# A change to a kernel

A Trainium2 kernel in raw Bass. Each change is traced through the code before it is run; then its result is given, and at the end why.

## The inputs

From the reference program:

~~~python
kernel_name = 'mk_perceiver_d1_seqx_r4_e1e522'
~~~

The reference program's inputs, by name, type and shape:

~~~text
x: float32 [64, 64, 256]
ctx_768: float32 [64, 256, 192]
L0_xattn_Wv: float32 [128, 256]
L0_xattn_bv: float32 [128]
L0_xattn_Wt: float32 [128, 192]
L0_xattn_bt: float32 [128]
L0_attn_wq: float32 [256, 256]
L0_attn_bq: float32 [256]
L0_attn_wk: float32 [256, 256]
L0_attn_bk: float32 [256]
L0_attn_wv: float32 [256, 256]
L0_attn_bv: float32 [256]
L0_attn_wo: float32 [256, 256]
L0_attn_bo: float32 [256]
L0_ffn_router_w: float32 [256, 14]
L0_ffn_w1: float32 [14, 256, 512]
L0_ffn_b1: float32 [14, 512]
L0_ffn_w2: float32 [14, 512, 256]
L0_ffn_b2: float32 [14, 256]
~~~

## The kernel

This version passes the check below. Parts that the changes do not touch are left out, as marked.

~~~python
from contextlib import ExitStack
import numpy as np
import concourse.bass as bass
from concourse import mybir
F32 = mybir.dt.float32
BF16 = mybir.dt.bfloat16
U32 = mybir.dt.uint32
I32 = mybir.dt.int32
ALU = mybir.AluOpType
ACT = mybir.ActivationFunctionType
AX = mybir.AxisListType
P = 128
B, S, D = 64, 64, 256
SC, DC, H = 256, 192, 128
NH, HD = 16, 16
E, F = 14, 512
NTOK = B * S
NT = NTOK // P
# ... lines 19 to 23 left out
HC = P // HD
NPAIR = NH // 2
RG = P // 2
HG = RG // HD
VW = 2 * (HD + 1)
# ... lines 29 to 32 left out
REGION = NTOK + P
PAD0 = 8
REC = 264
R_RSTD, R_MEAN, R_VAR, R_PROB, R_TOK = D, D + 1, D + 2, D + 3, D + 4
NOWHERE = 1 << 20
LN_EPS, ATT_EPS, COS_EPS = 1e-5, 1e-8, 1e-8
ZEROED, CONSTS = 4, 12
LO, HI = 8, 28
RING, RLO, RHI = 8, 12, 28
RESTS = 12
TURN = 4
GROUP = 4
# ... lines 45 to 50 left out
def need(engine, semaphore, value, most=None):
    if isinstance(value, int):
        if value <= 0:
            return
        if most is not None:
            value = min(value, most)
    engine.wait_ge(semaphore, value)
def run_steps(engine, step, first, last, lo=LO, hi=HI, turn=TURN):
    for i in range(first, lo):
# ... lines 60 to 65 left out
def live(t):
    return not isinstance(t, int) or 0 <= t < NT
def paired(t):
    return not isinstance(t, int) or 0 <= t < NB
def run_slots(engine, step, first, last, used_tab, begin=0):
    run_steps(engine, lambda i, k: step(i, k, (0, EVEN)), begin, EVEN + last, HEAD + 1, EVEN - 4, RECS)
    used = engine.value_load(used_tab[0:1, 0:1], min_val=0, max_val=NSLOT)
    with engine.If(used > EVEN):
        for i in range(EVEN + first, NSLOT + last):
# ... lines 75 to 77 left out
def arrivals(t, slot, ring, each):
    if isinstance(t, int):
        return each * (t // ring + 1)
    return (t - slot) * (each // ring) + each
def build(nc, x, ctxT, wvT, wtT, xb, wqT, wkT, avT, woT, bq, bk, bv, bo, boc, woN, routerT, w1, w2, b1T, b2, out):
    routed = nc.dram_tensor("routed", ((E + 1) * REGION, REC), F32).ap()
    ctx = ExitStack()
    with ctx:
        def sb(name, shape, dtype=F32):
            return ctx.enter_context(nc.sbuf_tensor(name, shape, dtype))
        def sem(name):
            return ctx.enter_context(nc.semaphore(name))
# ... lines 90 to 142 left out
        vd = arena[:, 8192:8192 + 4 * NPAIR * VW].rearrange("p (s b n j) -> p s b n j", s=2, b=2, n=NPAIR)
# ... lines 144 to 155 left out
        xn = sb("xn", [P, 2, D])
        xnT = sb("xnT", [P, 2, D])
        stats = sb("stats", [P, 2, 6])
        mv = sb("mv", [P, 2, 2, 2])
        mean = sb("mean", [P, NT])
        vareps = sb("vareps", [P, NT])
        rstd = sb("rstd", [P, NT])
# ... lines 163 to 170 stand in the diff
        rsum = sb("rsum", [P, NH])
        o_n = sb("o_n", [P, D])
        ov = sb("ov", [P, D])
        dot = sb("dot", [P, NH])
        coef = sb("coef", [P, NH])
        along = sb("along", [P, D])
        o_f = sb("o_f", [P, 2, D])
# ... lines 178 to 180 left out
        rec = sb("rec", [P, RING, REC])
# ... lines 182 to 191 left out
        lcs = sb("lcs", [P, GROUP, E])
        expl = sb("expl", [P, GROUP, E])
        lsum = sb("lsum", [P, GROUP])
        ranked = sb("ranked", [P, GROUP, E])
        rank = sb("rank", [P, GROUP])
        posf = sb("posf", [P, GROUP])
        pos = sb("pos", [P, RING, 1], U32)
# ... lines 199 to 218 left out
            return psum[:, n * 512:n * 512 + width]
        fold = bank(1)[:, 400:400 + 4 * E].rearrange("p (n e) -> p n e", e=E)
        def turn_bank(t):
            return bank(5 if isinstance(t, int) and t < 2 else 1, D)
        def hid_bank(p):
            return bank(4 * (1 - p))
        def t_bank(p, b):
# ... lines 226 to 232 stand in the diff
        y_out = [sem(f"y_out{n}") for n in range(4)]
        names = """
            first_made
            mask_made wv_in wt_in xb_in ctx_head_in consts_in zeroed consts_made vd_ones w2_in b2_in pads_out
# ... lines 237 to 243 stand in the diff
            lmax_ok lc_ok cand_ok arg_ok onehot_ok rank_psum ranked_ok rank_ok esum_ok earlier_ok
            lcs_ok expl_ok lsum_ok prob_ok token_ok
            posf_ok pos_ok head_psum head_ok count_psum plan columns_ok rows_psum plan_ok
            g_token g_xg g_xT_psum g_xT g_hT_psum g_hT g_y_psum g_ysum g_y
        """.split()
        s = {n: sem(n) for n in names}
        block = ctx.enter_context(nc.Block())
        @block.sync
        def _(sp):
# ... lines 253 to 256 left out
            def load_x(i, k):
                need(sp, x_in[k], arrivals(i - 4, k, 4, 16))
                sp.dma_start(tok[:, bass.ds(i * 2 * D, 2 * D)].rearrange("p (j d) -> p j d", j=2),
                             x[bass.ds(i * 2 * P, 2 * P), :].rearrange("(j p) d -> p j d", j=2)).then_inc(x_in[k], 16)
            def load_tokens(i, k):
                if isinstance(i, int) and i == 6:
                    for to, source in rest:
                        sp.dma_start(to, source).then_inc(s["consts_in"], 16)
                if isinstance(i, int) and i == 0:
                    load_x(0, 0)
                    sp.dma_start(ctx_in_sb[:, 0, 0:2 * SC], ctxT[0, :, 0:2 * SC]).then_inc(s["ctx_head_in"], 16)
                    load_x(1, 1)
                    sp.dma_start(ctx_in_sb[:, 0, 2 * SC:CW], ctxT[0, :, 2 * SC:CW]).then_inc(ctx_in[0], 16)
                else:
                    need(sp, s["t_psum"], i - 3)
                    sp.dma_start(ctx_in_sb[:, k], ctxT[bass.ds(i, 1)].rearrange("o p j -> (o p) j"))\
# ... lines 273 to 275 left out
            run_steps(sp, load_tokens, 0, NB, 8, 12)
            sp.wait_ge(s["consts_made"], CONSTS)
            sp.dma_start(routed.rearrange("(e r) c -> r e c", r=REGION)[0:P],
                         pad_rec[:, :].unsqueeze(1).broadcast_to([P, E + 1, REC])).then_inc(s["pads_out"], 16)
            sp.wait_ge(s["zeroed"], ZEROED)
            def attention_moves(i, k):
                p = k % 2
                if isinstance(i, int) and i == LO - 1:
                    sp.wait_ge(s["cos_sbuf"], NB)
                if live(i):
                    need(sp, s["s_psum"], i - 1)
                if isinstance(i, int) and i >= LO + W2N:
                    sp.wait_ge(s["x3_ok"], E)
                    for e in range(2 * (i - LO - W2N), min(2 * (i - LO - W2N) + 2, E)):
                        sp.dma_start(b2_s[:, e * D:(e + 1) * D], b2[e:e + 1, :].broadcast_to([P, D]))\
                            .then_inc(s["b2_in"], 16)
# ... lines 292 to 303 stand in the diff
                    for r in range(RING):
                        sp.wait_ge(rec_out[r], arrivals(NT - RING + r, r, RING, 16))
                e = sp.value_load(expert_tab[0:1, bass.ds(i, 1)], min_val=0, max_val=E - 1)
                at = sp.value_load(base_tab[0:1, bass.ds(i, 1)], min_val=0, max_val=E * REGION)
                def load_record():
                    need(sp, s["g_y"], i - RECS + 1)
                    need(sp, s["g_token"], i - RECS + 1)
                    sp.dma_start(slot_rec[:, k, :], routed[bass.ds(at, P), :]).then_inc(rec_in[k], 16)
                def load_w1():
                    need(sp, s["g_hT_psum"], i - 3)
                    sp.dma_start(w1_s[:, k % 4, :], w1[bass.ds(e, 1)].rearrange("o p j -> (o p) j"))\
# ... lines 315 to 321 left out
                if isinstance(i, int) and i == part[1] - 1:
                    for t in range(i - 3, i + 1):
                        sp.wait_ge(y_out[t % 4], arrivals(t, t % 4, 4, 16))
            run_steps(sp, attention_moves, 0, NT - 1, LO, LO + W2N)
            sp.wait_ge(s["head_ok"], 2)
            sp.wait_ge(s["pads_out"], 16)
            for r in range(RING):
                sp.wait_ge(rec_out[r], arrivals(HEADT - RING + r, r, RING, 16))
            load_slot(0, 0, (0, EVEN))
            attention_moves(NT - 1, (NT - 1) % TURN)
            run_slots(sp, load_slot, 0, 0, used_tab, 1)
        @block.gpsimd
        def _(pool):
# ... lines 335 to 339 left out
            def later_consts(i):
                if 4 <= i < 6:
                    half = 2 * NPAIR * VW
                    pool.memset(arena[:, 8192 + (i - 4) * half:8192 + (i - 3) * half], 0.0).then_inc(s["zeroed"], 1)
                    pool.memset((rec, pad_rec)[i - 4][:], 0.0).then_inc(s["zeroed"], 1)
                elif i == 6:
                    for tile, value in ((before16, 1.0), (zero_u, 0), (ones16, 1.0), (earlier, 1.0)):
                        pool.memset(tile[:], value).then_inc(s["consts_made"], 1)
                    pool.wait_ge(s["consts_made"], 4)
# ... lines 349 to 354 stand in the diff
                    pool.affine_select(out=head_of[:, :, :], in_=head_of[:, :, :], compare_op=ALU.is_gt, fill=0.0, base=1,
                                       pattern=[[-HD, HG], [-RG, 2]], channel_multiplier=1).then_inc(s["mask_made"], 1)
                    pool.wait_ge(s["mask_made"], 2)
                    pool.affine_select(out=head_of[:, :, :], in_=head_of[:, :, :], compare_op=ALU.is_gt, fill=0.0, base=HD,
                                       pattern=[[HD, HG], [RG, 2]], channel_multiplier=-1).then_inc(s["mask_made"], 1)
                    pool.wait_ge(s["mask_made"], 3)
                    pool.tensor_tensor(head_mask[:, :], head_of[:, :, 0], head_of[:, :, 1], ALU.add)\
                        .then_inc(s["mask_made"], 1)
                elif i == 7:
                    for tile, step, base, row in ((iota_e, 1, -E, 0), (region0, REGION, -P, 0), (slot_no, 0, -HEAD, 1),
# ... lines 365 to 370 left out
            def context_step(j, k):
                n, p, q = j + 4, k % 2, k % 2
                if paired(n):
                    need(pool, s["a_stats"], n + 1)
                    pool.tensor_tensor(pair_vareps[:, p], pair_mv[:, p, :, 1], eps[:, :].broadcast_to([P, 2]), ALU.add)\
# ... lines 376 to 381 left out
                if paired(b):
                    pair = bass.ds(b * 2, 2)
                    need(pool, s["stats_ok"], b + 1)
                    pool.tensor_tensor(vareps[:, pair], mv[:, 1 - p, :, 1], eps[:, :].broadcast_to([P, 2]), ALU.add)\
# ... lines 386 to 391 left out
                    pool.tensor_tensor(std[:, pair], vareps[:, pair], rstd[:, pair], ALU.mult).then_inc(s["std_ok"], 1)
                if paired(j):
                    need(pool, s["cos_sbuf"], j + 1)
                    both = tok[:, bass.ds(j * 2 * D, 2 * D)]
                    pool.tensor_tensor(both, both, cos[:, q, :], ALU.add).then_inc(s["tok_sum"], 1)
                if isinstance(j, int) and -2 <= j < 6:
                    later_consts(j + 2)
            def attention_step(i, k):
# ... lines 400 to 403 left out
                def settled(x, r):
                    grouped = x + GROUP - r % GROUP
                    need(pool, s["pos_ok"], grouped)
                    need(pool, s["prob_ok"], grouped)
                    need(pool, s["token_ok"], grouped)
                    need(pool, s["rstd3_ok"], grouped)
                def send(x, r):
                    if isinstance(x, int):
# ... lines 412 to 419 stand in the diff
                if live(y):
                    need(pool, s["coef_ok"], y + 1)
                    v_y = v_s[:, (k - 3) % 4, :].rearrange("p (h d) -> p h d", h=NH)
                    pool.tensor_tensor(along[:, :].rearrange("p (h d) -> p h d", h=NH), v_y,
                                       coef[:, :].unsqueeze(2).broadcast_to([P, NH, HD]), ALU.mult)\
                        .then_inc(s["along_ok"], 1)
                if live(w) and k % GROUP == GROUP - 1:
                    r = slice((k - 7) % RING, (k - 7) % RING + GROUP)
                    need(pool, s["stats3_ok"], w + 1)
                    pool.tensor_tensor(vareps3[:, :], rec[:, r, R_VAR], eps[:, :].broadcast_to([P, GROUP]), ALU.add)\
                        .then_inc(s["vareps3_ok"], GROUP)
                    pool.tensor_copy(rec[:, r, R_TOK].bitcast(U32), token_ids[:, bass.ds(w - 3, GROUP)])\
                        .then_inc(s["token_ok"], GROUP)
# ... lines 433 to 438 stand in the diff
                for x in sent:
# ... lines 440 to 447 stand in the diff
            pool.wait_ge(s["consts_made"], CONSTS)
            attention_step(0, 0)
            context_step(NB - 1, NB - 1)
            attention_step(1, 1)
            context_step(NB, NB)
            run_steps(pool, attention_step, 2, NT + 2, RLO, RHI, RING)
            def expert_step(i, k, part):
# ... lines 455 to 458 left out
                if within(t, part):
                    need(pool, rec_in[n], arrivals(t, n, RECS, 16))
                    if not isinstance(t, int) or t >= 4:
                        need(pool, y_out[r], arrivals(t - 4, r, 4, 16))
                    pool.tensor_tensor(token_of[:, r, :], slot_rec[:, n, R_TOK:R_TOK + 1].bitcast(U32), zero_u[:, :],
                                       ALU.add).then_inc(s["g_token"], 1)
                if not within(i, part):
                    return
                if isinstance(i, int) and i == HEAD:
                    for n in range(HEAD - 3, HEAD):
                        pool.wait_ge(y_out[n % 4], arrivals(n, n % 4, 4, 16))
# ... lines 470 to 475 left out
            send = attention_step(NT + 2, 2)
            for x in range(HEADT, HEADT + 3):
                send(x, x % RING)
            slot_step(0)
            send(HEADT + 3, (HEADT + 3) % RING)
            slot_step(1)
            attention_step(NT + 3, 3)
            slot_step(2)
            for x in range(NT - GROUP, NT - 2):
                send(x, x % RING)
            slot_step(3)
            for x in range(NT - 2, NT):
                send(x, x % RING)
            run_slots(pool, expert_step, -1, 0, used_tab, 4)
        @block.vector
        def _(dve):
            dve.wait_ge(s["first_made"], 5)
            def ones_of_values():
                dve.wait_ge(s["zeroed"], ZEROED)
                for q in range(2):
                    for b in range(2):
                        dve.memset(vd[0:S, q, b, :, HD:HD + 1], 1.0).then_inc(s["vd_ones"], 1)
                        dve.memset(vd[S:P, q, b, :, VW - 1:VW], 1.0).then_inc(s["vd_ones"], 1)
                dve.memset(ends[:, :, :], 0.0).then_inc(s["vd_ones"], 1)
            def context_step(j, k):
                v, t, n = j + 1, j + 3, j + 4
                p, q = (k + 1) % 2, k % 2
                def normalise():
                    need(dve, s["a_rstd"], t + 1)
                    need(dve, s["a_xT_psum"], t - 1)
                    for h in range(2):
                        made = dve.tensor_scalar(pair_xn[:, p, h * D:(h + 1) * D], rows(t * 2 + h), pair_mv[:, p, h, 0:1],
                                                 pair_rstd[:, p, h:h + 1], ALU.subtract, ALU.mult)
# ... lines 509 to 512 left out
                if paired(n):
                    need(dve, x_in[k], arrivals(n, k, 4, 16))
# ... lines 515 to 531 left out
                if paired(j):
# ... lines 533 to 535 left out
                    for h in range(2):
                        kept = dve.tensor_scalar(norm[:, q, h * SC:(h + 1) * SC], bank(2)[:, h * SC:(h + 1) * SC],
                                                 vnorm[:, q, h:h + 1], COS_EPS ** 2, ALU.mult, ALU.max)
# ... lines 539 to 551 left out
                if isinstance(v, int) and v == NB - 3:
                    dve.wait_ge(s["consts_in"], 16 * RESTS)
                    dve.wait_ge(s["csum_psum"], 1)
                    dve.scalar_tensor_tensor(av_s[:, :, D:DX], fold[:, 0:1, :].broadcast_to([P, KC, E]), -1.0 / D,
                                             rt_s[:, :, :], ALU.mult, ALU.add).then_inc(s["centre_ok"], 1)
                    dve.wait_ge(s["centre_ok"], 1)
                    dve.tensor_tensor(bor_s[:, :, :], av_s[:, :, D:DX],
                                      boc_s[:, :].unsqueeze(2).broadcast_to([P, KC, E]), ALU.mult).then_inc(s["bor_ok"], 1)
                if isinstance(v, int) and v == NB - 2:
                    dve.wait_ge(s["fold_psum"], 1)
                    dve.tensor_copy(wo_s[:, :, D:DX], fold[:, 1:1 + KC, :]).then_inc(s["fold_ok"], 1)
                    dve.tensor_copy(lbias[:, :], fold[:, 3, :]).then_inc(s["fold_ok"], 1)
                    dve.wait_ge(s["fold_ok"], 2)
                if paired(j):
                    need(dve, s["norms_inv"], j + 1)
                    need(dve, s["tok_sum"], j - 1)
                    dve.scalar_tensor_tensor(cos[:, q, :], rnorm[:, q, :], LOG_SCALE ** 0.5, bank(3), ALU.mult, ALU.mult)\
# ... lines 569 to 575 stand in the diff
                r = (k - 4) % RING
# ... lines 577 to 587 stand in the diff
                    return column.unsqueeze(2).broadcast_to([P, GROUP, E])
                experts = iota_e[:, :].unsqueeze(1).broadcast_to([P, GROUP, E])
                if live(y):
                    need(dve, s["o_psum"], y + 1)
                    dve.reciprocal(rsum[:, :], o_ps[:, :, HD]).then_inc(s["rsum_ok"], 1)
                if "counts" in aside:
                    aside["counts"]()
                if live(w):
                    need(dve, s["wo_psum"], w + 1)
                    need(dve, s["bo_added"], w + 1)
                    if not isinstance(w, int) or w >= RING:
                        need(dve, rec_out[r], arrivals(w - RING, r, RING, 16))
                    dve.tensor_tensor(rec[:, r, 0:D], bank(6, D), rows(w), ALU.add).then_inc(s["x3_ok"], 1)
                    need(dve, s["l1_ok"], w + 1)
                    dve.tensor_tensor(logit[:, k % GROUP, :], bank(6)[:, D:DX], l1[:, k % GROUP, :], ALU.add)\
                        .then_inc(s["logit_ok"], 1)
                if live(y):
                    need(dve, s["rsum_ok"], y + 1)
                    dve.tensor_tensor(o_n[:, :].rearrange("p (h d) -> p h d", h=NH), o_ps[:, :, 0:HD],
                                      rsum[:, :].unsqueeze(2).broadcast_to([P, NH, HD]), ALU.mult)\
                        .then_inc(s["on_ok"], 1)
                if live(w):
                    need(dve, s["x3_ok"], w + 1)
                    dve.bn_stats(stats3[:, :], rec[:, r, 0:D]).then_inc(s["stats3_raw"], 1)
                if gather:
                    need(dve, s["logit_ok"], w + 1)
                    dve.tensor_reduce(lmax[:, :], logit[:, :, :], AX.X, ALU.max).then_inc(s["lmax_ok"], GROUP)
                if live(w):
                    need(dve, s["stats3_raw"], w + 1)
                def normalise(t, p):
# ... lines 618 to 620 left out
                    dve.tensor_scalar(xn[:, p, :], rows(t), mean[:, bass.ds(t, 1)], rstd[:, bass.ds(t, 1)],
                                      ALU.subtract, ALU.mult).then_inc(s["xn_ok"], 1)
# ... lines 623 to 628 left out
                if scales:
                    need(dve, s["rstd3_ok"], of_last)
                    need(dve, s["expl_ok"], of_last - GROUP)
                    dve.tensor_tensor(lcs[:, :, :], lc[:, :, :], each(rec[:, done, R_RSTD]), ALU.mult)\
                        .then_inc(s["lcs_ok"], GROUP)
                if ranks:
                    need(dve, s["rank_psum"], of_last)
                    dve.tensor_tensor(ranked[:, :, :], rank_ps, onehot[:, :, :], ALU.mult)\
                        .then_inc(s["ranked_ok"], GROUP)
                if gather:
# ... lines 639 to 645 stand in the diff
                    aside["weighing"]()
                if live(y):
                    need(dve, s["ov_ok"], y + 1)
                    dve.tensor_reduce(dot[:, :], ov[:, :].rearrange("p (h d) -> p h d", h=NH), AX.X, ALU.add)\
                        .then_inc(s["dot_ok"], 1)
                if settle:
                    need(dve, s["ranked_ok"], of_last)
                    dve.tensor_reduce(rank[:, :], ranked[:, :, :], AX.X, ALU.add).then_inc(s["rank_ok"], GROUP)
                if gather:
                    need(dve, s["lc_ok"], of_group)
                    dve.scalar_tensor_tensor(cand[:, :, :], lc[:, :, :], 0.0, experts, ALU.is_ge, ALU.mult)\
                        .then_inc(s["cand_ok"], GROUP)
                if live(y):
                    need(dve, s["dot_ok"], y + 1)
                    need(dve, s["rvv_ok"], y + 1)
                    dve.tensor_tensor(coef[:, :], dot[:, :], rvv[:, (k - 3) % 4, :], ALU.mult).then_inc(s["coef_ok"], 1)
# ... lines 662 to 674 stand in the diff
                        .then_inc(s["posf_ok"], GROUP)
                if gather:
# ... lines 677 to 684 stand in the diff
                    dve.tensor_tensor(v_s[:, k % 4, :], bank(6, D), bv_s[:, :], ALU.add).then_inc(s["val_ok"], 1)
                if "finish" in aside:
                    aside["finish"]()
                if live(y):
# ... lines 689 to 716 stand in the diff
                if live(u):
                    need(dve, s["smax_ok"], u + 1)
                    need(dve, s["pT_psum"], u - 1)
                    if isinstance(u, int) and u == 0:
                        dve.wait_ge(s["tok_sum"], NB)
                    dve.tensor_tensor(prob[:, (k - 1) % 2, :].rearrange("p (h j) -> p h j", h=NH), s_ps,
                                      smax[:, :].unsqueeze(2).broadcast_to([P, NH, S]), ALU.subtract)\
                        .then_inc(s["centred"], 1)
            run_steps(dve, context_step, -4, NB - 3, 6, 10)
            attention_step(-1, 3)
# ... lines 727 to 729 left out
            attention_step(0, 0)
            context_step(NB - 1, NB - 1)
            attention_step(1, 1)
            context_step(NB, NB)
            done = [0]
            def plan(instruction):
                done[0] += 1
                instruction.then_inc(s["plan"], 1)
            def settle():
                dve.wait_ge(s["plan"], done[0])
            def sums_of(row):
                at, reach = 0, 1
                while reach < E:
                    plan(dve.tensor_tensor(ends[:, 1 - at, PAD0:], ends[:, at, PAD0:], ends[:, at, PAD0 - reach:-reach],
                                           ALU.add))
                    settle()
# ... lines 746 to 748 left out
            def head_counts():
                dve.wait_ge(s["head_psum"], 1)
                plan(dve.tensor_scalar(counts[:, :], count, -float(P), None, ALU.add))
            def head_plan():
                settle()
                plan(dve.tensor_copy(plan_i[:, :], counts[:, :]))
                settle()
                plan(dve.tensor_scalar(plan_i[:, :], plan_i[:, :], 7, None, ALU.arith_shift_right))
                settle()
                plan(dve.tensor_copy(ends[:, 0, PAD0:], plan_i[:, :]))
                settle()
                plan(dve.tensor_scalar(growth[:, :], ends[:, 0, PAD0:], -float(P), float(REGION), ALU.mult, ALU.add))
                settle()
                at = sums_of(ends)
                plan(dve.tensor_scalar(taken[:, :], ends[:, at, PAD0:], float(HEAD), None, ALU.min))
# ... lines 764 to 766 left out
                settle()
            def head_tables():
                plan(dve.tensor_reduce(expert_head[:, :], passed_head[:, :, :], AX.X, ALU.add))
                plan(dve.tensor_tensor(risen_head[:, :, :], passed_head[:, :, :],
                                       growth[0:1, :].unsqueeze(1).broadcast_to([1, HEAD, E]), ALU.mult))
                settle()
                dve.tensor_copy(expert_tab[:, 0:HEAD], expert_head[:, :]).then_inc(s["head_ok"], 1)
                plan(dve.tensor_reduce(base_head[:, :], risen_head[:, :, :], AX.X, ALU.add))
                settle()
                plan(dve.scalar_tensor_tensor(base_head[:, :], slot_row[0:1, :], float(P), base_head[:, :],
                                              ALU.mult, ALU.add))
                settle()
                dve.tensor_copy(base_tab[:, 0:HEAD], base_head[:, :]).then_inc(s["head_ok"], 1)
            def plan_counts():
                dve.wait_ge(s["count_psum"], 1)
                plan(dve.tensor_scalar(counts[:, :], count, -1.0, None, ALU.add))
                plan(dve.tensor_tensor(origin[:, 0:E], count, region0[0:NSLOT, :], ALU.add))
                plan(dve.memset(origin[:, E:E + 1], float(E * REGION + P * NSLOT)))
                settle()
                plan(dve.tensor_copy(plan_i[:, :], counts[:, :]))
                settle()
                plan(dve.tensor_scalar(plan_i[:, :], plan_i[:, :], 7, None, ALU.arith_shift_right))
                settle()
                plan(dve.tensor_copy(ends[:, 0, PAD0:], plan_i[:, :]))
                settle()
                return sums_of(ends)
            def plan_slots(at):
# ... lines 794 to 796 left out
                settle()
                plan(dve.scalar_tensor_tensor(origin[:, 0:E], ends[:, at, PAD0 - 1:-1], float(P), origin[:, 0:E],
                                              ALU.mult, ALU.add))
                plan(dve.tensor_scalar(passed[:, :], ends[:, at, PAD0:], slot_no[0:NSLOT, :], None, ALU.is_le))
                settle()
                plan(dve.tensor_tensor(rise[:, :], origin[:, 1:E + 1], origin[:, 0:E], ALU.subtract))
                plan(dve.tensor_reduce(slot_e[:, :], passed[:, :], AX.X, ALU.add))
                settle()
                plan(dve.tensor_tensor(risen[:, :], passed[:, :], rise[:, :], ALU.mult))
                plan(dve.tensor_scalar(slot_e[:, :], slot_e[:, :], float(E - 1), None, ALU.min))
                settle()
                plan(dve.tensor_reduce(slot_b[:, :], risen[:, :], AX.X, ALU.add))
                settle()
                plan(dve.tensor_scalar(slot_b[:, :], slot_b[:, :], origin[:, 0:1], slot_off[0:NSLOT, :], ALU.add, ALU.add))
                settle()
                dve.tensor_scalar(slot_b[:, :], slot_b[:, :], float(E * REGION), None, ALU.min)\
# ... lines 813 to 817 left out
            def normalise_slot(t, r):
                need(dve, rec_in[r], arrivals(t, r, RECS, 16))
                need(dve, s["g_xT_psum"], t - 1)
                dve.tensor_scalar(xg[:, r % 2, :], slot_rec[:, r, 0:D], slot_rec[:, r, R_MEAN:R_MEAN + 1],
                                  slot_rec[:, r, R_RSTD:R_RSTD + 1], ALU.subtract, ALU.mult).then_inc(s["g_xg"], 1)
            def finish_slot(u, r):
# ... lines 824 to 826 left out
                dve.tensor_tensor(ysum[:, p, :], bank(2 + p, D), b2_s[:, bass.ds(e * D, D)], ALU.add)\
                    .then_inc(s["g_ysum"], 1)
                need(dve, s["g_ysum"], u + 1)
                if not isinstance(u, int) or u >= 4:
                    need(dve, y_out[q], arrivals(u - 4, q, 4, 16))
                dve.scalar_tensor_tensor(yout[:, q, :], ysum[:, p, :], slot_rec[:, r, R_PROB:R_PROB + 1],
                                         slot_rec[:, r, 0:D], ALU.mult, ALU.add).then_inc(s["g_y"], 1)
            run_steps(dve, attention_step, 2, HEADT + 5, RLO, RHI, RING)
            dve.wait_ge(s["vd_ones"], 9)
            attention_step(HEADT + 5, 5, aside=(("counts", head_counts),))
            head_plan()
            attention_step(HEADT + 6, 6)
            head_tables()
            attention_step(HEADT + 7, 7)
            normalise_slot(0, 0)
            attention_step(NT, 0, ("tile", "ranked"), aside=(("between", lambda: normalise_slot(1, 1)),))
            def scales_of_group():
                attention_step(NT, 0, ("lcs",))
# ... lines 845 to 851 stand in the diff
            dve.wait_ge(s["b2_in"], 16 * E)
            finish_slot(0, 0)
            finish_slot(1, 1)
            attention_step(NT + 3, 3)
            normalise_slot(5, 5)
            finish_slot(2, 2)
            attention_step(NT + 4, 4, ("ranked",))
            attention_step(NT + 4, 4, ("lcs",))
            attention_step(NT + 4, 4, ("routes",))
            normalise_slot(6, 6)
            finish_slot(3, 3)
            attention_step(NT + 4, 4, ("probs",))
            at = plan_counts()
            normalise_slot(7, 7)
# ... lines 866 to 869 left out
            def expert_step(i, k, part):
                t, u = i + 1, i - 1
                if within(t, part):
                    normalise_slot(t, (k + 1) % RECS)
# ... lines 874 to 877 left out
        def _(act):
# ... lines 879 to 882 left out
            def context_step(i, k):
# ... lines 884 to 897 left out
                if paired(n):
                    need(act, s["a_xT_psum"], n + 1)
                    need(act, s["v_psum"], n - 1)
                    act.activation(pair_xnT[:, q, :], bank(0), ACT.Copy).then_inc(s["a_xT"], 1)
                if isinstance(n, int) and n == NB:
                    attention_step(-1, 3)
# ... lines 904 to 908 left out
            def copy_probabilities(v, p):
                need(act, s["pT_psum"], v + 1)
                need(act, s["o_psum"], v - 1)
                act.activation(probT[:, p, :], psum[:, 1024:2048], ACT.Copy).then_inc(s["pT_ok"], 1)
            def route_exponents(z):
                need(act, s["lcs_ok"], z + 1)
                need(act, s["lsum_ok"], z - 3)
                act.activation(expl[:, :, :], lcs[:, :, :], ACT.Exp).then_inc(s["expl_ok"], GROUP)
            def copy_output(y, q):
                need(act, s["oT_psum"], y + 1)
                need(act, s["wo_psum"], y - 1)
                act.activation(oT[:, q, :], bank(5, D), ACT.Copy).then_inc(s["oT_ok"], 1)
            def exponentiate(u, q):
# ... lines 922 to 934 stand in the diff
                p, t, u, v, y, z = k % 2, i + 1, i - 1, i - 2, i - 3, i - 5
                if live(i):
                    need(act, s["qk_psum"], i + 1)
                    for c in range(KC):
                        last = act.activation(kT[:, p, c * P:(c + 1) * P], bank(4)[:, c * P:(c + 1) * P],
                                              ACT.Identity, bias=bk_s[:, c:c + 1])
                    last.then_inc(s["k_ok"], 1)
                if live(v):
                    copy_probabilities(v, p)
                if live(z) and k % GROUP == 0:
                    route_exponents(z)
                if live(i):
                    need(act, s["s_psum"], i - 1)
                    for c in range(KC):
                        last = act.activation(qT[:, p, c * P:(c + 1) * P], bank(4)[:, (KC + c) * P:(KC + c + 1) * P],
                                              ACT.Identity, bias=bq_s[:, c:c + 1])
                    last.then_inc(s["q_ok"], 1)
                if live(y):
                    copy_output(y, (k - 3) % 2)
                def spread_keys(places):
                    for g in places:
                        last = act.activation(kd[:, p, :, :, g * S:(g + 1) * S],
                                              kT[:, p, :].rearrange("p (c b j) -> p c b j", c=KC, b=2), ACT.Copy,
                                              scale=head_mask[:, g:g + 1])
                    return last
                if live(i):
                    need(act, s["k_ok"], i + 1)
                    spread_keys((0, 1))
                if live(t):
                    need(act, s["xT_psum"], t + 1)
                    need(act, s["val_psum"], t - 1)
                    act.activation(xnT[:, 1 - p, :], bank(5, D), ACT.Copy).then_inc(s["xT_ok"], 1)
                if live(i):
                    spread_keys((2, 3)).then_inc(s["kd_ok"], 1)
                if live(u):
                    exponentiate(u, (k - 1) % 2)
                if live(u):
                    spread_values(u, (k - 1) % 2, (k - 1) % 4)
# ... lines 973 to 976 left out
            act.wait_ge(s["mask_made"], 4)
            attention_step(0, 0)
            context_step(NB + 1, NB + 1)
            run_steps(act, attention_step, 1, NT, RLO)
            def copy_slot(t, q):
                need(act, s["g_xT_psum"], t + 1)
                need(act, s["g_hT_psum"], t - 1)
                act.activation(xgT[:, q, :], turn_bank(t), ACT.Copy).then_inc(s["g_xT"], 1)
# ... lines 985 to 1033 left out
        def _(pe):
# ... lines 1035 to 1041 left out
            def context_step(i, k):
                t, p, n, u, q = i, k % 2, i + 1, i - 1, (k - 1) % 2
                if paired(t):
# ... lines 1045 to 1047 left out
                    else:
                        need(pe, ctx_in[k], arrivals(t, k, 4, 16))
# ... lines 1050 to 1075 left out
                if isinstance(n, int) and n == NB:
                    pe.wait_ge(s["t_sbuf"], NB - 1)
                    attention_step(-1, 3)
                if paired(t):
                    for b in range(2):
                        r = slice(b * CB, (b + 1) * CB)
                        mm = pe.matmul(t_bank(p, b), wt_s[r, 1, :], ctx_in_sb[r, k, 4 * SC:CW], start=False, stop=True)
                    mm.then_inc(s["t_psum"], 1)
                if paired(u):
                    need(pe, s["t_sbuf"], u + 1)
                    need(pe, s["cos_sbuf"], u)
                    for b in range(2):
                        h = slice(b * S, (b + 1) * S)
                        pe.matmul(bank(2)[h, :], ones[:, h], tsq[:, q, b * 2 * SC:(b + 1) * 2 * SC], start=True, stop=True)
                    for j in range(2):
                        for b in range(2):
                            h = slice(b * S, (b + 1) * S)
                            mm = pe.matmul(bank(3)[h, j * SC:(j + 1) * SC], vT[:, q, j * P + b * S:j * P + (b + 1) * S],
# ... lines 1094 to 1114 left out
            def turn_probabilities(v, p):
                need(pe, s["exp_ok"], v + 1)
                need(pe, s["pT_ok"], v)
# ... lines 1118 to 1120 left out
                mm.then_inc(s["pT_psum"], 1)
# ... lines 1122 to 1139 left out
            def weigh_values(v, p):
                need(pe, s["pT_ok"], v + 1)
                need(pe, s["vd_ok"], v + 1)
                need(pe, s["on_ok"], v)
                for n in range(NPAIR):
                    for b in range(2):
                        h = slice(b * S, (b + 1) * S)
                        mm = pe.matmul(bank(7)[h, n * VW:(n + 1) * VW], probT[:, p, n * P + b * S:n * P + (b + 1) * S],
                                       vd[:, p, b, n, :], start=True, stop=True)
# ... lines 1149 to 1156 left out
            def attention_step(i, k):
                p, t, u, v, y, w = k % 2, i + 1, i - 1, i - 2, i - 3, i - 4
                def scores(c):
                    q = (k - 1) % 2
                    for b in range(2):
                        h = slice(b * S, (b + 1) * S)
                        for g in range(2):
                            r = slice(g * RG, (g + 1) * RG)
                            mm = pe.matmul(bank(g)[h, c * HG * S:(c + 1) * HG * S],
                                           qT[r, q, c * P + b * S:c * P + (b + 1) * S], kd[r, q, c, b, :],
                                           start=True, stop=True)
                    return mm
                def before_scores():
                    if live(u):
                        q = (k - 1) % 2
                        need(pe, s["q_ok"], u + 1)
                        need(pe, s["kd_ok"], u + 1)
                        need(pe, s["centred"], u)
                def all_scores():
                    if live(u):
                        scores(0)
                        scores(1).then_inc(s["s_psum"], 1)
# ... lines 1179 to 1196 left out
                if live(i):
# ... lines 1198 to 1204 left out
                    mm.then_inc(s["val_psum"], 1)
# ... lines 1206 to 1235 left out
            attention_step(0, 0)
            context_step(NB, NB)
            pe.wait_ge(s["vnorm_sbuf"], NB)
            attention_step(1, 1)
            pe.wait_ge(s["cos_sbuf"], NB)
            run_steps(pe, attention_step, 2, NT + 1)
            def expert_of(u):
                return pe.value_load(expert_tab[0:1, bass.ds(u, 1)], min_val=0, max_val=E - 1)
            def first_layer(i, r):
# ... lines 1245 to 1247 left out
                need(pe, w1_in[r], arrivals(i, r, 4, 16))
# ... lines 1249 to 1276 left out
            pe.wait_ge(s["centred"], NT)
# ... lines 1278 to 1329 left out
def rows_first(a, parts):
    n = a.shape[0] // parts
    return np.ascontiguousarray(a.reshape(parts, n, a.shape[1]).transpose(1, 0, 2))
def columns(a):
    return np.ascontiguousarray(a.reshape(-1, P).T)
def in_order(a):
    n = a.reshape(KC, 2, HG, HD, -1).transpose(1, 0, 2, 3, 4)
# ... lines 1337 to 1367 left out
def kernel(**inputs):
# ... lines 1369 to 1376 left out
    return result.results[0]["out"].reshape(B, S, D)
~~~

## The check

Each version is built for the chip and then run in the instruction-level simulator with its race detector on. The run must end, and the outputs must be finite and agree with the reference within bounds. A version can fail by a data race, a semaphore race, a deadlock, NaN or inf, wrong values, a read of memory that it has not written, or a refusal by the build. The simulator fills memory that was never written with NaN and refuses most reads of bytes that still belong to an earlier tile.

## Change 1, to the kernel above

~~~diff
--- before.py
+++ after.py
@@ -163,8 +163,7 @@
         qT = sb("qT", [P, 2, KC * P])
         kT = sb("kT", [P, 2, KC * P])
         v_s = sb("v_s", [P, 4, D])
-        v_swap = sb("v_swap", [P, 2, D])
-        vv = sb("vv", [P, D])
+        vv = sb("vv", [P, NH, HD + 1])
         vvsum = sb("vvsum", [P, NH])
         rvv = sb("rvv", [P, 4, NH])
         smax = sb("smax", [P, NH])
@@ -226,7 +225,6 @@
             return bank(4 + 2 * p + b)
         x_in = [sem(f"x_in{n}") for n in range(4)]
         ctx_in = [sem(f"ctx_in{n}") for n in range(4)]
-        swap_in = [sem(f"swap_in{n}") for n in range(2)]
         rec_out = [sem(f"rec_out{n}") for n in range(RING)]
         rec_in = [sem(f"rec_in{n}") for n in range(RECS)]
         w1_in = [sem(f"w1_in{n}") for n in range(4)]
@@ -237,7 +235,7 @@
             a_stats_raw a_stats a_vareps a_rstd a_xn a_xT_psum a_xT t_psum t_sbuf v_psum v_sbuf
             vnorm_psum vnorm_sbuf dots_psum norms_kept norms_log norms_inv cos_sbuf tok_sum
             stats_raw stats_ok vareps_ok rstd_ok xn_ok xT_psum xT_ok qk_psum k_ok q_ok
-            val_psum val_ok vv_ok vvsum_raw rvv_raw rvv_ok vd_ok kd_ok s_psum smax_ok centred exp_ok pT_psum pT_ok
+            val_psum val_ok vv_ok vvsum_ok rvv_ok vd_ok kd_ok s_psum smax_ok centred exp_ok pT_psum pT_ok
             o_psum rsum_ok on_ok ov_ok dot_ok coef_ok along_ok of_ok oT_psum oT_ok wo_psum x3_ok
             bo_added stats3_raw stats3_ok vareps3_ok rstd3_ok std_ok l1_ok logit_ok
             csum_psum centre_ok bor_ok fold_psum fold_ok
@@ -292,12 +290,6 @@
                 if not isinstance(i, int):
                     sp.dma_start(w2_s[:, bass.ds((i - LO) * W2C, W2C)],
                                  w2[bass.ds(i - LO, 1)].rearrange("o p j -> (o p) j")).then_inc(s["w2_in"], 16)
-                if live(i):
-                    need(sp, s["val_ok"], i + 1)
-                    need(sp, s["vd_ok"], i - 1)
-                    for b in range(2):
-                        sp.dma_start(v_swap[(1 - b) * S:(2 - b) * S, p, :], v_s[b * S:(b + 1) * S, k, :])\
-                            .then_inc(swap_in[p], 16)
             def load_slot(i, k, part):
                 if isinstance(i, int) and i == HEAD:
                     sp.wait_ge(s["plan_ok"], 3)
@@ -349,6 +341,8 @@
                     pool.affine_select(out=before16[:, :], in_=before16[:, :], compare_op=ALU.is_gt, fill=0.0, base=0,
                                        pattern=[[1, P]], channel_multiplier=-1).then_inc(s["consts_made"], 1)
                     pool.iota(token_ids[:, :], [[P, NT]], base=0, channel_multiplier=1).then_inc(s["consts_made"], 1)
+                elif i == 3:
+                    pool.memset(vv[:, :, HD], ATT_EPS).then_inc(s["mask_made"], 1)
                 elif i == 2:
                     pool.memset(head_of[:, :, :], 1.0).then_inc(s["mask_made"], 1)
                     pool.wait_ge(s["mask_made"], 1)
@@ -412,8 +406,6 @@
                         settled(x, r)
                     pool.indirect_dma_start(out=routed, out_offset=bass.IndirectOffsetOnAxis(ap=pos[:, r, :], axis=0),
                                             in_=rec[:, r, :], in_offset=None).then_inc(rec_out[r], 16)
-                if not isinstance(x, int):
-                    settled(x, (k - 9) % RING)
                 if live(y):
                     need(pool, s["on_ok"], y + 1)
                     pool.tensor_tensor(ov[:, :], o_n[:, :], v_s[:, (k - 3) % 4, :], ALU.mult).then_inc(s["ov_ok"], 1)
@@ -433,6 +425,8 @@
                     need(pool, s["vareps3_ok"], w + 1)
                     pool.tensor_tensor(rec[:, r, R_RSTD], vareps3[:, :], mhalf[:, :].broadcast_to([P, GROUP]), ALU.pow)\
                         .then_inc(s["rstd3_ok"], GROUP)
+                if not isinstance(x, int):
+                    settled(x, (k - 9) % RING)
                 if live(i):
                     need(pool, s["xn_ok"], i + 1)
                     pool.tensor_tensor(rows(i), rows(i), bo_s[:, :], ALU.add).then_inc(s["bo_added"], 1)
@@ -440,8 +434,9 @@
                     send(x, x % RING if isinstance(x, int) else (k - 9) % RING)
                 if live(i):
                     need(pool, s["val_ok"], i + 1)
-                    need(pool, s["vvsum_raw"], i)
-                    pool.tensor_tensor(vv[:, :], v_s[:, k % 4, :], v_s[:, k % 4, :], ALU.mult).then_inc(s["vv_ok"], 1)
+                    need(pool, s["vvsum_ok"], i)
+                    v_i = v_s[:, k % 4, :].rearrange("p (h d) -> p h d", h=NH)
+                    pool.tensor_tensor(vv[:, :, 0:HD], v_i, v_i, ALU.mult).then_inc(s["vv_ok"], 1)
                 return send
             run_steps(pool, context_step, -4, NB - 1, 6, 10)
             pool.wait_ge(s["consts_in"], 16 * RESTS)
@@ -569,7 +564,7 @@
                         .then_inc(s["cos_sbuf"], 1)
                 if isinstance(j, int) and j == NB - 4:
                     ones_of_values()
-            def attention_step(i, k, parts=("tile", "ranked", "lcs", "routes", "probs"), aside=()):
+            def attention_step(i, k, parts=("tile", "ranked", "lcs", "sums", "late"), aside=()):
                 t, u, y, w, z = i + 1, i - 1, i - 3, i - 4, i - 5
                 if "tile" not in parts:
                     u = y = w = NT
@@ -577,11 +572,14 @@
                 gather = live(w) and k % GROUP == GROUP - 1
                 settle = live(z) and k % GROUP == 0
                 ranks, scales = settle and "ranked" in parts, settle and "lcs" in parts
-                settle, shares = settle and "routes" in parts, settle and "probs" in parts
+                late = live(i - 6) and k % GROUP == 1 and "late" in parts
+                sums = settle and ("sums" in parts or "routes" in parts)
+                settle, shares = late or settle and "routes" in parts, late or settle and "probs" in parts
                 aside = dict(aside)
-                done = slice(k % RING, k % RING + GROUP)
+                first = (k - k % GROUP) % RING
+                done = slice(first, first + GROUP)
                 of_group = i - 3
-                of_last = i - 4
+                of_last = i - 4 - k % GROUP
                 o_ps = bank(7, NH * (HD + 1)).rearrange("p (h d) -> p h d", h=NH)
                 rank_ps = bank(7)[:, 400:400 + GROUP * E].rearrange("p (t e) -> p t e", t=GROUP)
                 def each(column):
@@ -639,7 +637,7 @@
                     need(dve, s["lmax_ok"], of_group)
                     dve.tensor_tensor(lc[:, :, :], logit[:, :, :], each(lmax[:, :]), ALU.subtract)\
                         .then_inc(s["lc_ok"], GROUP)
-                if settle:
+                if sums:
                     dve.tensor_reduce(esum[:, :], onehot[:, :, :].rearrange("p t e -> p e t"), AX.X, ALU.add)\
                         .then_inc(s["esum_ok"], GROUP)
                 if "weighing" in aside:
@@ -662,13 +660,12 @@
                 if gather:
                     need(dve, s["cand_ok"], of_group)
                     dve.tensor_reduce(arg[:, :], cand[:, :, :], AX.X, ALU.min).then_inc(s["arg_ok"], GROUP)
-                if settle:
+                if sums:
                     need(dve, s["esum_ok"], of_last)
                     dve.tensor_tensor(earlier[:, :], earlier[:, :], esum[:, :], ALU.add).then_inc(s["earlier_ok"], GROUP)
                 if live(u):
                     need(dve, s["vv_ok"], u + 1)
-                    dve.tensor_reduce(vvsum[:, :], vv[:, :].rearrange("p (h d) -> p h d", h=NH), AX.X, ALU.add)\
-                        .then_inc(s["vvsum_raw"], 1)
+                    dve.tensor_reduce(vvsum[:, :], vv[:, :, :], AX.X, ALU.add).then_inc(s["vvsum_ok"], 1)
                 if settle:
                     need(dve, s["rank_ok"], of_last)
                     dve.scalar_tensor_tensor(posf[:, :], arg[:, :], float(REGION), rank[:, :], ALU.mult, ALU.add)\
@@ -677,8 +674,18 @@
                     need(dve, s["arg_ok"], of_group)
                     dve.tensor_tensor(onehot[:, :, :], experts, each(arg[:, :]), ALU.is_equal)\
                         .then_inc(s["onehot_ok"], GROUP)
+                if shares:
+                    need(dve, s["expl_ok"], of_last)
+                    dve.tensor_reduce(lsum[:, :], expl[:, :, :], AX.X, ALU.add).then_inc(s["lsum_ok"], GROUP)
                 if live(w):
                     dve.bn_aggr(rec[:, r, R_MEAN:R_MEAN + 2], stats3[:, :]).then_inc(s["stats3_ok"], 1)
+                if settle:
+                    need(dve, s["posf_ok"], of_last)
+                    dve.tensor_scalar(pos[:, done, 0], posf[:, :], float(E * REGION), None, ALU.add)\
+                        .then_inc(s["pos_ok"], GROUP)
+                if shares:
+                    need(dve, s["lsum_ok"], of_last)
+                    dve.reciprocal(rec[:, done, R_PROB], lsum[:, :]).then_inc(s["prob_ok"], GROUP)
                 if live(i):
                     need(dve, s["val_psum"], i + 1)
                     need(dve, s["along_ok"], i - 3)
@@ -689,28 +696,15 @@
                     need(dve, s["along_ok"], y + 1)
                     need(dve, s["oT_psum"], y - 1)
                     dve.tensor_tensor(o_f[:, (k - 3) % 2, :], o_n[:, :], along[:, :], ALU.subtract).then_inc(s["of_ok"], 1)
-                if shares:
-                    need(dve, s["expl_ok"], of_last)
-                    dve.tensor_reduce(lsum[:, :], expl[:, :, :], AX.X, ALU.add).then_inc(s["lsum_ok"], GROUP)
-                if settle:
-                    need(dve, s["posf_ok"], of_last)
-                    dve.tensor_scalar(pos[:, done, 0], posf[:, :], float(E * REGION), None, ALU.add)\
-                        .then_inc(s["pos_ok"], GROUP)
                 if live(i):
                     dve.scalar_tensor_tensor(l1[:, k % GROUP, :], bank(6)[:, D:DX], std[:, bass.ds(i, 1)], lbias[:, :],
                                              ALU.mult, ALU.add).then_inc(s["l1_ok"], 1)
-                if live(u):
-                    need(dve, s["vvsum_raw"], u + 1)
-                    dve.tensor_scalar(vvsum[:, :], vvsum[:, :], ATT_EPS, None, ALU.add).then_inc(s["rvv_raw"], 1)
                 s_ps = psum[:, 0:NH * S].rearrange("p (h j) -> p h j", h=NH)
                 if live(u):
                     need(dve, s["s_psum"], u + 1)
                     dve.tensor_reduce(smax[:, :], s_ps, AX.X, ALU.max).then_inc(s["smax_ok"], 1)
-                if shares:
-                    need(dve, s["lsum_ok"], of_last)
-                    dve.reciprocal(rec[:, done, R_PROB], lsum[:, :]).then_inc(s["prob_ok"], GROUP)
                 if live(u):
-                    need(dve, s["rvv_raw"], u + 1)
+                    need(dve, s["vvsum_ok"], u + 1)
                     dve.reciprocal(rvv[:, (k - 1) % 4, :], vvsum[:, :]).then_inc(s["rvv_ok"], 1)
                 if "between" in aside:
                     aside["between"]()
@@ -845,7 +839,7 @@
             def routes_of_group():
                 attention_step(NT, 0, ("routes",))
             scales_of_group()
-            attention_step(NT + 1, 1, aside=(("weighing", lambda: normalise_slot(2, 2)), ("finish", routes_of_group)))
+            attention_step(NT + 1, 1, ("tile",), aside=(("weighing", lambda: normalise_slot(2, 2)), ("finish", routes_of_group)))
             attention_step(NT, 0, ("probs",))
             normalise_slot(3, 3)
             attention_step(NT + 2, 2, aside=(("weighing", lambda: normalise_slot(4, 4)),))
@@ -922,13 +916,13 @@
                 need(act, s["centred"], u + 1)
                 act.activation(prob[:, q, :], prob[:, q, :], ACT.Exp, scale=HD ** -0.5).then_inc(s["exp_ok"], 1)
             def spread_values(u, q, r):
-                need(act, swap_in[q], arrivals(u, q, 2, 32))
+                need(act, s["val_ok"], u + 1)
                 need(act, s["o_psum"], u - 1)
                 def heads(tile, odd):
                     return tile.rearrange("p (n o d) -> p n o d", n=NPAIR, o=2)[:, :, odd]
                 act.activation(vd[0:S, q, 0, :, 0:HD], heads(v_s[0:S, r, :], 0), ACT.Copy)
-                act.activation(vd[S:P, q, 0, :, HD + 1:VW - 1], heads(v_swap[S:P, q, :], 1), ACT.Copy)
-                act.activation(vd[0:S, q, 1, :, 0:HD], heads(v_swap[0:S, q, :], 0), ACT.Copy)
+                act.activation(vd[S:P, q, 0, :, HD + 1:VW - 1], heads(v_s[0:S, r, :], 1), ACT.Copy)
+                act.activation(vd[0:S, q, 1, :, 0:HD], heads(v_s[S:P, r, :], 0), ACT.Copy)
                 act.activation(vd[S:P, q, 1, :, HD + 1:VW - 1], heads(v_s[S:P, r, :], 1), ACT.Copy)\
                     .then_inc(s["vd_ok"], 1)
             def attention_step(i, k):
~~~

### Trace

1. The hunks, in order.
   - `v_swap` goes; `vv` becomes `[P, NH, HD + 1]`.
   - The `swap_in` semaphores go.
   - `vvsum_raw` and `rvv_raw` give way to `vvsum_ok`.
   - The SP swap DMAs go, with their waits on `val_ok` and `vd_ok`.
   - Pool gains a memset of `vv[:, :, HD]` at `i == 3`, counted on `mask_made`.
   - Pool's loop-time `settled` moves below the `vareps3` block.
   - Pool squares into `vv[:, :, 0:HD]`.
   - DVE gains `late`, `sums`, `first` and a new `of_last`; the esum and earlier guards change; the reduce takes 17 columns.
   - `lsum`, `pos` and `prob` move ahead of `val_ok`; the eps add goes.
   - The tail call at `NT + 1` takes `("tile",)`.
   - ACT `spread_values` reads `v_s` across partition halves.

2. Does `spread_values` still fetch the same values? The old DMA put `v_s[b*S:(b+1)*S]` into `v_swap[(1-b)*S:(2-b)*S]`, so `v_swap[S:P]` was `v_s[0:S]` and `v_swap[0:S]` was `v_s[S:P]`. The new operands are exactly those. Input starts at partition 0 and output at 64, or the reverse, with 64 partitions each. The Trainium skill takes an operand's partitions from dim 0 of its own access pattern, and its hold model for VectorE treats input and output start quadrants separately; for ScalarE it states no rule that they must agree. Both starts are on quadrant edges, which supports legality, with a little doubt left.

3. Is `v_s` ready and kept? ACT waits `val_ok` at `u + 1`, after DVE wrote slot `u % 4`. DVE rewrites the slot for tile u+4 after `along_ok >= u + 1`. `along(u)` follows `on_ok`, which follows `o_psum(u)`, and PE's `weigh_values` waited `vd_ok >= u + 1`. The ACT reads are therefore finished before the rewrite.

4. The removed SP chain also carried `zeroed`: SP waited `ZEROED`, then issued the DMA, and ACT waited `swap_in`. Could ACT now write `vd` before Pool's memset of it? `ones_of_values` on DVE waits `zeroed` at `j == NB - 4`, ahead of `attention_step(0, 0)` in DVE's program. So `val_ok >= 1` implies the zeros, and the ones DVE wrote earlier on its strict FIFO too. Overwrite of `vd` stays guarded by `o_psum`, `u - 1`. Closed.

5. SP now runs ahead: does w2 land in live memory? At i = 7 it waits `cos_sbuf` NB; at i = 8 it waits `s_psum >= 7`. PE's tile 6 scores waited `centred >= 6`, and DVE's `centred` for u = 0 waited `tok_sum` NB, so the context phase is drained. Loads of b2 keep `x3_ok`. At the end, `head_ok` comes after DVE step 30, so `s_psum >= 30` is already met when `attention_moves(NT - 1)` runs, and slots 1 onward load earlier than under `val_ok` 32. Where `w1_s` and `slot_rec` lie is in left-out lines.

6. Who writes the 17th column of `vv`? Pool at context step j = 1 (`i == 3`), static since the range runs to 6. It never touches it again; the squares go to columns 0..15. DVE's first reduce waits `vv_ok >= 1`, a later Pool instruction. Each Q7 core serves its own 16 partitions in order, and completion joins all eight, so the memset has landed. The sum is 16 squares plus 1e-8, the old value up to rounding. `vvsum_ok >= i` guards overwriting `vv`, and the reciprocal waits `vvsum_ok >= u + 1`. In the loop, before the next reduce DVE waits `rsum_ok >= y + 1`, raised by a DVE instruction issued after that reciprocal, which covers the overwrite of `vvsum`.

7. `mask_made` now ends at 5, while ACT waits 4. Could the fifth increment stand in for the head-mask add? The `i == 2` branch runs first with its own waits at 1, 2, 3 and issues the add as the fourth; the vv memset is issued a step later on the same queue and can only raise the count afterwards. Harmless on a monotone wait.

8. The index arithmetic of `late`. Tiles 0..3 gather at i = 7; at i = 8, k = 0: `first` = 0, `of_last` = 4, with ranked, lcs, esum and earlier. At i = 9, k = 1: `live(3)`, `first` = 0, `of_last` = 4, with rank, posf, lsum, pos and prob. At i = 5, `live(-1)` is false. At i = 13, k = 5: `first` = 4, `of_last` = 8, tiles 4..7. At i = 17, k = 1: `first` = 0, `of_last` = 12, tiles 8..11. All correct. `arg` and `onehot` are rewritten only at k % 4 == 3, `ranked` at 0, so the delayed reads still see their group.

9. Does the delay deadlock Pool and DVE? In the loop, Pool step 17 waits `pos_ok >= 12` (x = 8, r = 0), supplied by DVE step 17. Before supplying it DVE needs `ov_ok >= 15`, which Pool step 17 issues above the moved `settled`, and `vv_ok >= 17`, from Pool step 16. It also needs `bo_added >= 14`, from step 13. Pool's `along` needs `coef_ok >= 15`, issued on DVE before posf. No cycle. For integer steps the `sent` list is left out; the loop's `(k - 9) % RING` gives x = i − 9, and with that i = 9 behaves alike.

10. ACT: `route_exponents` at i = 12 waits `lsum_ok >= 4`, raised at DVE step 9. DVE step 9 waits `expl_ok >= 4`, issued at ACT step 8 after `lcs_ok` of DVE step 8. Closed. `pos` and `R_PROB` overwrite at step 17: DVE passed `rec_out` for tiles 0..3 at steps 12..15, and those were sent at Pool steps 9..12.

11. The tail. From the k arguments HEADT = 24. Step 29, k = 5, runs late for tiles 20..23; earlier was summed at 28, so `head_counts` sees 24 tiles. At NT, `("tile","ranked")` gives neither sums nor late. `("lcs",)` scales. `NT + 1` has k = 1 and would have been late again, but `("tile",)` excludes it. `("routes",)` does esum, rank, earlier and pos once; `("probs",)` does lsum and prob once. `NT + 4` repeats these four parts. Each count rises by GROUP once per group, ending at 32.

12. Weighing up: no fault follows from the printed lines. The riskiest new access is ACT writing `vd` straight from `v_s` without the SP chain; it is closed by `need(act, s["val_ok"], u + 1)` together with DVE's `wait_ge(s["zeroed"], ZEROED)`. What remains is the unseen placement of the slot buffers and the unseen `sent` list. The forecast is that the check passes.

Verdict before the run: it passes the check (chance of passing: 83 in 100).

### Result

The version passed the check. It also gave the right result on a Trainium2 chip.

## Why change 1 passed

A near version deadlocked:

~~~text
DeadlockException: Deadlock detected!
simulate(): machine quiescent with 10 timeline(s) still parked — deadlock:
  Core 0: DVE waits for PL, PL waits for DVE.
  The program has branches, so an instruction said to be still to come may never run.
  Core 0: DVE is stuck at I-3323 (TensorReduce, kernel.py:647): ov_ok (Sem190) is 10 and must be >= 11. PL I-1653 (TensorTensor, kernel.py:413) adds 1 on each pass of its loop, and PL is stuck in that loop at I-1678; 14 more instructions would add to it.
[cut]
~~~

From that version to this one:

~~~diff
--- before.py
+++ after.py
@@ -407,6 +407,4 @@
                     pool.indirect_dma_start(out=routed, out_offset=bass.IndirectOffsetOnAxis(ap=pos[:, r, :], axis=0),
                                             in_=rec[:, r, :], in_offset=None).then_inc(rec_out[r], 16)
-                if not isinstance(x, int):
-                    settled(x, (k - 9) % RING)
                 if live(y):
                     need(pool, s["on_ok"], y + 1)
@@ -428,4 +426,6 @@
                     pool.tensor_tensor(rec[:, r, R_RSTD], vareps3[:, :], mhalf[:, :].broadcast_to([P, GROUP]), ALU.pow)\
                         .then_inc(s["rstd3_ok"], GROUP)
+                if not isinstance(x, int):
+                    settled(x, (k - 9) % RING)
                 if live(i):
                     need(pool, s["xn_ok"], i + 1)
~~~

The tightest place is Pool's move of the loop-time `settled`. The change delays `pos` by one step: `late` issues it at k % 4 == 1, whereas the kernel before issued it at k % 4 == 0.

The loop starts at `RLO` = 12. At i = 12, x = 3 and `settled` asks `pos_ok` >= 4, met at DVE step 9. At i = 13, k = 5, x = 4 and r = 4, so it asks `pos_ok` >= 8. Only DVE step 13 supplies that, and DVE step 13 first runs `need(dve, s["ov_ok"], y + 1)` with y = 10, that is `ov_ok` >= 11.

In the near version `settled` stands above the `ov` product, so Pool waits for DVE before issuing what DVE waits for. The message agrees: `ov_ok` "is 10 and must be >= 11", and I-1653, one of the `ov` products in Pool's loop, adds 1 to it on each pass, while Pool is stuck in that same loop. The wait at I-1678 is not named; likely it is `pos_ok` >= 8.

In the passing version `ov`, `along` and the `vareps3` block come first, so `ov_ok` reaches 11 and DVE goes on to `pos` and `prob`. Before the change, the high placement was safe because DVE step 12 already gave `pos_ok` 8. The rule comes from the code and the message: each queue runs in program order, so a wait must not stand ahead of the increment its supplier needs.

The trace in hindsight. The forecast was right. Step 9 decided it: it put `ov_ok` above the moved `settled` and found no cycle, testing step 17 (`pos_ok` >= 12, `ov_ok` >= 15). The tightest early trip is step 13 (8 and 11), and the same reasoning holds there. Steps 5 and 9 leaned on left-out lines: the placement of `w1_s` and `slot_rec`, and the `sent` list. The pass settles the doubt in step 2, since ACT's cross-half copies built and gave right values on the chip too. It also clears the unseen placements of step 5 for the run made.

To carry over. When a change delays a producer's increment by a step, recheck every wait on it in the other engine's loop: the wait must stand after the increments which the producer needs in that same step. Try the first loop trips with real counts.
